# A change to a kernel

A Trainium2 kernel in raw Bass. Each change is traced through the code before it is run; then its result is given, and at the end why.

## The inputs

From the reference program:

~~~python
kernel_name = 'mk_hybrid_d1_jaxref_r8_3f8856'
~~~

The reference program's inputs, by name, type and shape:

~~~text
L0_attn_a_x: float32 [2, 1024, 128]
L0_attn_a_norm_w: float32 [128]
L0_attn_a_in_proj_w: float32 [512, 128]
L0_attn_a_conv_w: float32 [256, 1, 4]
L0_attn_a_conv_b: float32 [256]
L0_attn_a_x_proj_w: float32 [40, 256]
L0_attn_a_dt_proj_w: float32 [256, 8]
L0_attn_a_dt_proj_b: float32 [256]
L0_attn_a_A_log: float32 [256, 16]
L0_attn_a_D: float32 [256]
L0_attn_a_out_proj_w: float32 [128, 256]
L0_attn_b_norm_w: float32 [128]
L0_attn_b_in_proj_w: float32 [772, 128]
L0_attn_b_conv_w: float32 [512, 4]
L0_attn_b_conv_b: float32 [512]
L0_attn_b_dt_bias: float32 [4]
L0_attn_b_A_log: float32 [4]
L0_attn_b_D: float32 [4]
L0_attn_b_ssm_norm_w: float32 [256]
L0_attn_b_out_proj_w: float32 [128, 256]
L0_attn_b_post_norm_w: float32 [128]
L0_attn_b_gate_w: float32 [384, 128]
L0_attn_b_up_w: float32 [384, 128]
L0_attn_b_down_w: float32 [128, 384]
L0_ffn_gate_weight: float32 [8, 128]
L0_ffn_shared_gate_up: float32 [1876, 128]
L0_ffn_shared_down: float32 [128, 938]
L0_ffn_experts_gate_up: float32 [8, 1876, 128]
L0_ffn_experts_down: float32 [8, 128, 938]
~~~

## The kernel

This version passes the check below. Parts that the changes do not touch are left out, as marked.

~~~python
import itertools
from contextlib import ExitStack
import numpy as np
import concourse.bass as bass
from concourse import mybir
F32 = mybir.dt.float32
F32R = mybir.dt.float32r
I32 = mybir.dt.int32
ALU = mybir.AluOpType
ACT = mybir.ActivationFunctionType
AX = mybir.AxisListType
P = 128
BATCH, SEQ = 2, 1024
T = BATCH * SEQ
CH = 512
NCH = T // CH
# ... lines 17 to 30 left out
TOP = 2
TT = T // P
TILES = NI + 1
RING = 3
GATHERS = 8
SLOT_TILES = (TOP * T + EXPERTS * (P - 1)) // P
# ... lines 37 to 56 left out
def cols(c):
    return slice(c * CH, (c + 1) * CH)
def load_stage(k, d):
# ... lines 60 to 64 left out
    k.eye = k.sb("eye", [P, P])
    k.half = k.sb("half", [P, P])
    k.eps = k.sb("eps", [P, 4])
    k.ps = k.ctx.enter_context(nc.psum_tensor("ps", [P, 8, CH], F32))
# ... lines 69 to 87 left out
    with nc.Block() as block:
        @block.sync
        def _(sp):
            for c in range(NCH):
                sp.dma_start(k.x[:, cols(c)], d["xT"][:, cols(c)]).then_inc(k.x_loaded[c], 16)
                if c == 0:
                    sp.dma_start(k.eye[:, :], d["eye"]).then_inc(k.diagonal_loaded, 16)
# ... lines 95 to 138 left out
class Norm:
# ... lines 140 to 146 left out
    CENT, VAR = 4, 0
    def of_tensor(self, pe):
        k, nc = self.k, self.nc
        pe.wait_ge(k.cent_set, 1)
        def variance(c):
            pe.wait_ge(self.squared, c + 1)
            nc.tensor.matmul(k.ps[:, self.VAR + c, :], k.ones[:, :], self.sq_at(c), start=True, stop=True)\
                .then_inc(self.var_ready, 1)
        for c in range(NCH):
            if self.loaded is not None:
                pe.wait_ge(self.loaded[c], 16)
            nc.tensor.matmul(k.ps[:, self.CENT + c, :], k.cent[:, :], k.x[:, cols(c)], start=True, stop=True)\
# ... lines 159 to 162 left out
    def of_scalar(self, act):
        k, nc = self.k, self.nc
        def square(c):
            act.wait_ge(self.centred, c + 1)
            nc.scalar.activation(self.sq_at(c), k.ps[:, self.CENT + c, :], ACT.Square).then_inc(self.squared, 1)
        nc.scalar.preload_act_table_set(LOG_EXP)
        act.wait_ge(k.eps_set, 1)
        def joint(c):
            act.wait_ge(self.var_ready, c + 1)
            nc.scalar.activation(self.joint_at(c), k.ps[:, self.VAR + c, :], ACT.Ln, bias=self.small)\
# ... lines 173 to 175 left out
        def plain(c):
            nc.scalar.activation(self.plain_at(c), k.ps[:, self.VAR + c, :], ACT.Ln, bias=k.eps[:, 0:1])\
# ... lines 178 to 196 left out
    def keep_centred(self, dve, a, b):
        k, nc = self.k, self.nc
        for c in range(a, b):
            dve.wait_ge(self.squared, c + 1)
            nc.vector.tensor_copy(k.xn[:, cols(c)], k.ps[:, self.CENT + c, :]).then_inc(self.kept, 1)
    def scale(self, dve, a, b):
        k, nc = self.k, self.nc
        for c in range(a, b):
            dve.wait_ge(self.joint_ready, c + 1)
            nc.vector.tensor_tensor(self.place(c), k.ps[:, self.CENT + c, :], self.joint_at(c), ALU.mult)\
# ... lines 207 to 214 left out
def mixer_a_stage(k, d):
    nc, ps = k.nc, k.ps
# ... lines 217 to 232 left out
    RING = 4
# ... lines 234 to 278 left out
    with stage, nc.Block() as block:
        @block.sync
        def _(sp):
# ... lines 282 to 288 left out
            sp.dma_start(k.xn_rows[0:1, :], d["eye"][0:1, :]).then_inc(k.first_row, 16)
# ... lines 290 to 313 left out
        def _(pe):
# ... lines 315 to 397 left out
            def accumulate(m):
                g, n = divmod(m, NST)
                for f in range(FT):
# ... lines 401 to 407 left out
                    nc.tensor.matmul(ps[:, Y + f, :], k.eye[:, :], hc[:, s % WAITING, :],
# ... lines 409 to 439 left out
        def _(act):
            def both(v, c):
# ... lines 442 to 452 left out
            def softplus_exp(c):
                act.wait_ge(rest_done, (c + 1) * FT)
                nc.scalar.activation(both(du, c), both(du, c), ACT.Exp, scale=-1.0).then_inc(exp_done, 1)
            def softplus_log(c):
                act.wait_ge(exp_done, c + 1)
                nc.scalar.activation(both(du, c), both(du, c), ACT.Ln, bias=1.0).then_inc(log_done, 1)
# ... lines 459 to 479 left out
            def between(g, s):
# ... lines 481 to 489 left out
                if s == 9:
                    if c < NCH:
                        act.wait_ge(o_read, use(g, TAPS1) + 1)
                        nc.scalar.activation(both(u, c), both(u, c), ACT.Silu).then_inc(u_ready, 1)
# ... lines 494 to 497 left out
                    nc.scalar.activation(both(sz, g), both(sz, g), ACT.Silu).then_inc(z_ready, 1)
# ... lines 499 to 556 left out
        def _(dve):
# ... lines 558 to 567 left out
            def add(g):
                dve.wait_ge(o_ready, use(g + 1, PROJECT) + 1)
                dve.wait_ge(x_folded, g + 1)
                nc.vector.tensor_tensor(k.x[:, cols(g)], k.x[:, cols(g)], ps[:, O, :], ALU.add).then_inc(o_read, 1)
# ... lines 572 to 611 left out
            nc.vector.tensor_tensor(k.cent[:, :], k.eye[:, :], k.ones[:, :], ALU.subtract).then_inc(k.cent_set, 1)
# ... lines 613 to 627 left out
            for f in range(FT):
                nc.vector.tensor_scalar(skip[:, f, :], k.eye[:, :], k.vec[:, VA_D + f:VA_D + f + 1], None, ALU.mult)\
# ... lines 630 to 657 left out
        def _(pool):
            def both(v, c):
# ... lines 660 to 663 left out
            for half in range(2):
                if half:
                    pool.wait_ge(sel_set, 1)
                src = k.eye[32 * half:32 * half + 32, 32 * half:32 * half + NST]
# ... lines 668 to 682 left out
            def half_sequence(g):
                for s in range(STEPS):
# ... lines 685 to 696 left out
                    if g + 1 < NCH:
                        if s == 24:
                            pool.wait_ge(log_done, g + 2)
                            pool.wait_ge(o_read, use(g, DT1) + 1)
                            nc.gpsimd.tensor_tensor(both(delta, g + 1), both(delta, g + 1), both(du, g + 1), ALU.add)\
                                .then_inc(delta_ready, 1)
                        if s == 26:
                            pool.wait_ge(delta_ready, g + 2)
                            nc.gpsimd.tensor_tensor(both(du, g + 1), both(delta, g + 1), both(u, g + 1), ALU.mult)\
# ... lines 706 to 719 left out
def ffn_stage(k, d, which, tag, cleared, ready, out=None, logs=None, following=None):
    nc, ps = k.nc, k.ps
# ... lines 722 to 742 left out
    best, weights, slot_f, tiles_below, lane = [sb(n, [P, TOP, TT]) for n in
                                                "best weights slot_f tiles_below lane".split()]
    weight_hi, weight_lo = [sb(n, [P, TOP, TT], F32R) for n in ("weight_hi", "weight_lo")]
    total, upto, keep, more = [sb(n, [P, EXPERTS, TT]) for n in "total upto keep more".split()]
    tiles, tiles_upto = [sb(n, [P, EXPERTS]) for n in ("tiles", "tiles_upto")]
    past = sb("past", [1, SLOT_TILES, EXPERTS - 1])
    found = sb("found", [1, SLOT_TILES])
    H0 = HALVES[0]
    gates = work[:, 0:2 * H0].rearrange("p (h m) -> p h m", h=2)
    cross = work[:, 2 * H0:2 * H0 + 2 * P].rearrange("p (b m) -> p b m", b=2)
    xt = rounded[:, 2 * H0 + 2 * P:2 * H0 + 6 * P].rearrange("p (v b m) -> p v b m", v=2, b=2)
    tokens = work[:, :].rearrange("p (t m) -> p t m", m=P)
    PAIRS, SLOTS = TOP * TT, SLOT_TILES + 1
    spots = ring[:, RING - 1, 0:3 * PAIRS * SLOTS].rearrange("p (b w j) -> p b w j", b=PAIRS, w=3)
    passed = raw_ring[:, RING - 1, 3 * PAIRS * SLOTS:3 * PAIRS * SLOTS + PAIRS * (SLOTS + 1)]\
        .rearrange("p (b j) -> p b j", b=PAIRS)
    lanes = lane_rows[:, 0:PAIRS, :]
    both = rows[:, 0:PAIRS, :].rearrange("p (a t) m -> p a t m", a=TOP)
    x_loaded = k.gathered
    def gathered(j):
        before = len(range(j % GATHERS, SLOT_TILES, GATHERS))
        return 16 * (j // GATHERS + 1 + which * before)
    w_loaded = sems(" ".join(f"w_loaded{b}" for b in range(RING)))
    out_loaded = sems(" ".join(f"out_loaded{g}" for g in range(NCH)))
    plain_loaded, centred, squared, var_ready, log_done, rstd_ready, normed, x_high, x_low, logits_ready, tokens_turned, \
        tokens_copied, rows_stored, step, exp_ready, chosen_ready, counts_ready, spots_ready, found_ready, \
        source_ready, share_ready, table_ready, w_high, w_ready, g_ready, gu_ready, silu_done, prod_done, high_ready, \
        low_ready, summed, x_added, rest_zero, x_turned, xt_high, xt_low, gates_ready, ups_ready, gates_silu, \
        prods_ready, prods_turned, q_high, q_low, cross_ready, outs_ready, both_ready, tokens_ready, out_added, \
        stored = sems(
            "plain_loaded centred squared var_ready log_done rstd_ready normed x_high x_low logits_ready tokens_turned "
            "tokens_copied rows_stored router_step exp_ready chosen_ready counts_ready spots_ready found_ready "
            "source_ready share_ready table_ready w_high w_ready g_ready gu_ready silu_done prod_done high_ready "
            "low_ready summed x_added rest_zero x_turned xt_high xt_low gates_ready ups_ready gates_silu "
            "prods_ready prods_turned q_high q_low cross_ready outs_ready both_ready tokens_ready out_added "
            "stored")
    if following is not None:
        next_centred, next_squared, next_var, next_loaded, next_log = sems(
            "next_centred next_squared next_var next_loaded next_log")
    sent = k.outputs_sent
    sent_before = 16 * SLOT_TILES * which
# ... lines 784 to 792 stand in the diff
    done = 0 if logs is not None else ready
    CENT = (0, 1, 2, 3) if logs is None else (0, 1, 7, 4)
    VAR = (5, 6, 7, 4) if logs is None else (5, 6, 3, 1)
    def pace(q):
        return 0 if q <= 3 else 5 if q < 9 else 1 if q < PLAIN else 3
    plain_dn = prods[:, 1, :].rearrange("p (i m) -> p i m", i=TILES)
    def split(n):
        return max(0, n - PLAIN)
    L = EXPERTS
    N = TT * EXPERTS
    FOUND = 3 * N
    at = L + TT
    thresholds = k.fc[:, L:at]
    numbers = k.fc[0:1, at:at + SLOT_TILES]
    ring_steps = k.fc[0:1, at + SLOT_TILES:at + SLOT_TILES + EXPERTS - 1]
    at += SLOT_TILES + EXPERTS - 1
    edges = k.fc[:, at:at + SLOTS + 1]
    lane_numbers = k.fc[:, at + SLOTS + 1:]
    def sq(c):
        return norm_sq[:, c // 2, (c % 2) * CH:(c % 2 + 1) * CH]
    def rs(c):
        if c < ready:
            return logs[:, c, :]
        return norm_rs[:, c // 2, (c % 2) * CH:(c % 2 + 1) * CH]
    def gate_at(q, m):
        return prods[0:m, 0, (q % 2) * CH:(q % 2 + 1) * CH]
    def up_at(q, m):
        return ps[0:m, UPS[q % 3], :]
    def p_at(half, q, m):
        n = (q if q < NPRE else q + 2) % 4
        return half[0:m, n // 2, (n % 2) * CH:(n % 2 + 1) * CH]
    def k_of(i):
        return P if i < NI else TAIL
    def wide(v):
        return v[:, :].unsqueeze(2).to_broadcast([P, TT, EXPERTS])
    def down_of(ring, place):
        return ring[:, place, 2 * GW:EW].rearrange("p (i h m) -> p i h m", i=TILES, h=2)
    with stage, nc.Block(no_gpsimd_drain=True) as block:
        @block.sync
        def _(sp):
            def load_expert(n):
# ... lines 834 to 852 left out
            for n in range(RING + 1, EXPERTS + 1):
                at = 2 * SLOT_TILES + n - RING
                first = sp.value_load(table[0:1, at:at + 1], min_val=1, max_val=SLOT_TILES)
# ... lines 856 to 858 left out
            for g in range(NCH):
                for a in range(TOP):
                    r = a * T + g * CH
                    sp.dma_start(both[:, a, 4 * g:4 * g + 4, :],
                                 k.token_rows[r:r + CH, :].rearrange("(t p) m -> p t m", p=P))\
                        .then_inc(out_loaded[g], 16)
            if following is not None:
                sp.dma_start(following.w_in[:, :], d["w_inB"]).then_inc(next_loaded, 16)
                sp.dma_start(following.head_rows[:, :, :].rearrange("p a b -> p (a b)"), d["headsB"].partition_broadcast(P))\
                    .then_inc(next_loaded, 16)
                sp.dma_start(following.w_out[:, :, :], d["w_outB"]).then_inc(next_loaded, 16)
                sp.wait_ge(next_loaded, 48)
            if out is not None:
                for g in range(NCH):
                    sp.wait_ge(out_added, g + 1)
# ... lines 874 to 876 left out
        def _(pool):
# ... lines 878 to 922 left out
            for g in range(NCH):
                pool.wait_ge(out_loaded[g], 16 * TOP)
                part = slice(4 * g, 4 * g + 4)
                nc.gpsimd.tensor_tensor(both[:, 0, part, :], both[:, 0, part, :], both[:, 1, part, :], ALU.add)\
                    .then_inc(both_ready, 1)
        @block.tensor
        def _(pe):
            def centre(c):
                nc.tensor.matmul(ps[:, CENT[c], :], k.cent[:, :], k.x[:, cols(c)], start=True, stop=True)\
                    .then_inc(centred, 1)
            def variance(c):
                pe.wait_ge(squared, c - ready + 1)
                nc.tensor.matmul(ps[:, VAR[c], :], k.ones[:, :], sq(c), start=True, stop=True)\
# ... lines 936 to 943 left out
            def turn_tokens(c):
                if c:
                    pe.wait_ge(tokens_copied, c)
                for t in range(4):
                    last = nc.tensor.transpose(ps[:, XT, t * P:(t + 1) * P],
                                               k.xn[:, (4 * c + t) * P:(4 * c + t + 1) * P], k.eye[:, :])
# ... lines 950 to 954 left out
            def gate_up(q):
# ... lines 956 to 958 left out
                if logs is None and q == 1:
                    pe.wait_ge(normed, 1)
                if logs is not None and q == 1:
                    pe.wait_ge(log_done, 2)
                if logs is not None and q == 2:
# ... lines 964 to 983 left out
            def down(q):
# ... lines 985 to 987 left out
                if q == 2 * TILES:
                    pe.wait_ge(x_added, 1)
                if q < PLAIN:
                    pe.wait_ge(prod_done, q + 1)
                    nc.tensor.matmul(ps[:, SUMS[c], :], plain_dn[:, i, :], p_at(norm_sq, q, P),
# ... lines 993 to 995 left out
                product(ps[:, SUMS[c], :], k.sh_dn[:, i, 0, :], k.sh_dn[:, i, 1, :],
# ... lines 997 to 1010 left out
            def turn_products(j):
# ... lines 1012 to 1014 left out
                for i in range(TILES):
                    m = LAST_ROWS if i == NI and j else P
                    last = nc.tensor.transpose(ps[0:m, TR + i // 4, (i % 4) * P:(i % 4 + 1) * P],
                                               prods[:, j % 2, i * P:i * P + m], k.eye[:, :])
# ... lines 1019 to 1024 left out
            def down_tile(j):
# ... lines 1026 to 1029 left out
                for i in range(TILES):
                    a, w = slice(i * P, (i + 1) * P), 2 * GW + 2 * i * P
                    last = nc.tensor.matmul(ps[:, Y2, 0:2 * P], q_hi[:, j % 2, a], in_ring(place, w, w + 2 * P),
                                            start=(i == 0), stop=(i == NI), skip_group_check=True)
                    if i < NI:
                        nc.tensor.matmul(ps[:, Y2, 0:P], q_lo[:, j % 2, a], in_ring(place, w, w + P),
                                         start=False, stop=False, skip_group_check=True)
                last.then_inc(summed, 1)
            def turn_row(j):
# ... lines 1039 to 1041 left out
                if j == 0:
                    pe.wait_ge(x_added, 2)
                if j == 1:
                    pe.wait_ge(x_added, 3)
                nc.tensor.transpose(ps[:, XB if j else XB0, 0:P], rows[:, j, :], k.eye[:, :]).then_inc(x_turned, 1)
# ... lines 1047 to 1071 left out
                    down_tile(j - 2)
                turn_products(j - 1)
                place = expert_of(j)
                for half in range(2):
                    expert_half(j, place, half)
            for c in range(ready, NCH):
                centre(c)
            if logs is None:
                logits_of(0)
                variance(3)
            else:
                logits_of(0)
                variance(2)
                variance(3)
            turn_tokens(0)
            pe.wait_ge(k.shared_ready, 6)
            pe.wait_ge(plain_loaded, 16)
            for q in range(NPRE):
                gate_up(q)
                if q < 3:
                    logits_of(1 + q)
                if 0 < q < NCH:
                    turn_tokens(q)
                if q == COUNT:
                    count()
                if q == FIND:
                    find_tokens()
                if q == NPRE - 1:
                    turn_row(0)
                if q >= 2:
                    down(q - 2)
            down(NPRE - 2)
            first_tile()
            pe.wait_ge(share_ready, 1)
            for j in range(1, SLOT_TILES):
                tile(j)
            down_tile(SLOT_TILES - 2)
            turn_products(SLOT_TILES - 1)
            gate_up(NPRE)
            gate_up(NPRE + 1)
# ... lines 1112 to 1133 stand in the diff
                    nc.tensor.matmul(ps[:, NEXT_CENT[c], :], k.cent[:, :], k.x[:, cols(c)], start=True, stop=True)\
                        .then_inc(next_centred, 1)
                def variance_next(c):
                    pe.wait_ge(next_squared, c + 1)
# ... lines 1138 to 1143 stand in the diff
                variance_next(1)
                centre_next(3)
                variance_next(2)
                variance_next(3)
        @block.scalar
        def _(act):
            def square(c):
                act.wait_ge(centred, c + 1 - ready)
                nc.scalar.activation(sq(c), ps[:, CENT[c], :], ACT.Square).then_inc(squared, 1)
            def log(c):
                act.wait_ge(var_ready, c + 1 - ready)
                nc.scalar.activation(rs(c), ps[:, VAR[c], :], ACT.Ln, bias=k.eps[:, 0:1]).then_inc(log_done, 1)
            def rstd(c):
                if c >= ready:
                    act.wait_ge(log_done, c + 1 - ready)
                nc.scalar.activation(rs(c), rs(c), ACT.Exp, scale=-0.5).then_inc(rstd_ready, 1)
            def split_x(c):
                if c >= done:
                    act.wait_ge(normed, c + 1 - done)
                nc.scalar.activation(x_hi[:, cols(c)], k.xn[:, cols(c)], ACT.Copy).then_inc(x_high, 1)
            def copy_tokens(c):
                act.wait_ge(tokens_turned, c + 1)
                nc.scalar.activation(tokens[:, 4 * c:4 * c + 4, :].rearrange("p t m -> p (t m)"), ps[:, XT, :], ACT.Copy)\
                    .then_inc(tokens_copied, 1)
            def silu(q):
                m = k_of(q % TILES)
                act.wait_ge(g_ready, q + 1)
                if q >= 2:
                    act.wait_ge(prod_done, q - 1)
                nc.scalar.activation(gate_at(q, m), ps[0:m, G + q % 2, :], ACT.Silu).then_inc(silu_done, 1)
            def high(q):
                m = k_of(q % TILES)
                act.wait_ge(prod_done, q + 1)
                if 4 <= q < NPRE:
                    act.wait_ge(summed, q - 3)
                if q >= NPRE:
                    act.wait_ge(summed, SLOT_TILES + max(NPRE, q - 3))
                nc.scalar.activation(p_at(q_hi, q, m), up_at(q, m), ACT.Copy).then_inc(high_ready, 1)
            def evac(j):
                for half in range(2):
# ... lines 1184 to 1206 left out
            if logs is None:
# ... lines 1208 to 1221 left out
            if logs is None:
                copy_tokens(0)
                split_x(1)
            def exponentials():
                act.wait_ge(step, 2)
                nc.scalar.activation(prob[:, :, :], logit[:, :, :], ACT.Exp).then_inc(exp_ready, 1)
            for q in range(NPRE):
                if q == NPRE - 1:
                    high(q - 1)
                silu(q)
                if logs is not None and q == 0:
                    copy_tokens(0)
                    split_x(1)
                if q == 3:
                    exponentials()
                if PLAIN < q < NPRE - 1:
                    high(q - 1)
                if 0 < q < NCH:
                    copy_tokens(q)
                if q in (4, 8):
                    split_x(1 + q // 4)
            act.wait_ge(rows_stored, 16 * TOP * NCH)
            act.wait_ge(share_ready, 1)
            turned(0)
            high(NPRE - 1)
            for j in range(SLOT_TILES):
                tile(j)
            crossed(SLOT_TILES - 2)
            evac(SLOT_TILES - 1)
            silu(NPRE)
            crossed(SLOT_TILES - 1)
            for q in range(NPRE + 1, NQ):
                silu(q)
                high(q - 1)
            high(NQ - 1)
            if following is not None:
                def square_next(c):
                    act.wait_ge(next_centred, c + 1)
                    nc.scalar.activation(work[:, cols(c)], ps[:, NEXT_CENT[c], :], ACT.Square).then_inc(next_squared, 1)
                def log_next(c):
                    act.wait_ge(next_var, c + 1)
                    nc.scalar.activation(following.joint[:, cols(c)], ps[:, NEXT_VAR[c], :], ACT.Ln, bias=k.eps[:, 2:3])\
                        .then_inc(next_log, 1)
# ... lines 1265 to 1272 stand in the diff
                log_next(1)
                rstd_next(0)
                square_next(3)
                log_next(2)
                rstd_next(1)
                log_next(3)
                rstd_next(2)
                rstd_next(3)
        @block.vector
        def _(dve):
            count = [0]
            def then(ins):
                count[0] += 1
                ins.then_inc(step, 1)
            def settled():
                dve.wait_ge(step, count[0])
            def normalise(c):
                dve.wait_ge(rstd_ready, c + 1 - done)
                nc.vector.tensor_tensor(k.xn[:, cols(c)], k.xn[:, cols(c)] if c < ready else ps[:, CENT[c], :], rs(c), ALU.mult).then_inc(normed, 1)
            def x_rest(c):
                dve.wait_ge(x_high, c + 1)
                nc.vector.tensor_tensor(x_lo[:, cols(c)], k.xn[:, cols(c)], x_hi[:, cols(c)].bitcast(F32),
                                        ALU.subtract).then_inc(x_low, 1)
            def softmax():
                dve.wait_ge(logits_ready, NCH)
                logits = ps[:, R, 0:N].rearrange("p (t e) -> p t e", e=EXPERTS)
                then(nc.vector.tensor_reduce(top[:, :], logits, AX.X, ALU.max))
                settled()
                then(nc.vector.tensor_tensor(logit[:, :, :], logits, wide(top), ALU.subtract))
                then(nc.vector.memset(keep[:, :, :], 1.0))
                settled()
                then(nc.vector.memset(keep[:, :, 0:1], 0.0))
                dve.wait_ge(exp_ready, 1)
                then(nc.vector.tensor_reduce(den[:, :], prob[:, :, :], AX.X, ALU.add))
                settled()
                then(nc.vector.reciprocal(den[:, :], den[:, :]))
                settled()
                then(nc.vector.tensor_tensor(prob[:, :, :], prob[:, :, :], wide(den), ALU.mult))
            def choose(left, n):
                settled()
# ... lines 1313 to 1465 left out
                nc.vector.tensor_tensor(share[:, :], share[:, :], LO, ALU.add).then_inc(share_ready, 1)
            def product(q):
                c, i = divmod(q, TILES)
                m = k_of(i)
                dve.wait_ge(silu_done, q + 1)
                if i < NI:
                    dve.wait_ge(gu_ready, c * NI + i + 1)
                    up = up_at(q, m)
                else:
                    up = ps[UT:UT + TAIL, G + q % 2, :]
                if split(q - 2):
                    dve.wait_ge(low_ready, split(q - 2))
                if 4 <= q < PLAIN:
                    dve.wait_ge(summed, q - 3)
                to = p_at(norm_sq, q, m) if q < PLAIN else up_at(q, m)
                nc.vector.tensor_tensor(to, gate_at(q, m), up, ALU.mult).then_inc(prod_done, 1)
            def low(q):
                m = k_of(q % TILES)
                dve.wait_ge(high_ready, split(q + 1))
                nc.vector.tensor_tensor(p_at(q_lo, q, m), up_at(q, m), p_at(q_hi, q, m).bitcast(F32), ALU.subtract)\
                    .then_inc(low_ready, 1)
            def add(c):
                done = (c + 1) * TILES
                dve.wait_ge(summed, done if done <= NPRE else done + SLOT_TILES)
                nc.vector.tensor_tensor(k.x[:, cols(c)], k.x[:, cols(c)], ps[:, SUMS[c], :], ALU.add)\
                    .then_inc(x_added, 1)
            def evac(j):
                for half in range(2):
                    dve.wait_ge(q_high, 2 * j + half + 1)
                    n = CH - half * P
                    a = slice(half * CH, half * CH + n)
                    last = nc.vector.tensor_tensor(q_lo[:, j % 2, a], ps[:, TR + half, 0:n],
                                                   q_hi[:, j % 2, a].bitcast(F32), ALU.subtract)
                    if half:
                        a = slice(NI * P, TILES * P)
                        last = nc.vector.tensor_tensor(q_hi[UT:UT + TAIL, j % 2, a], ps[0:TAIL, TR + 1, n:CH],
                                                       q_hi[0:TAIL, j % 2, a].bitcast(F32), ALU.subtract)
                    last.then_inc(q_low, 1)
            def finish(j):
                dve.wait_ge(cross_ready, j + 1)
# ... lines 1506 to 1511 stand in the diff
                                        xt[:, 0, j % 2, :].bitcast(F32), ALU.subtract).then_inc(xt_low, 1)
            def tile(j):
                if j:
                    turned(j)
                if j >= 2:
                    finish(j - 2)
                if j >= 1:
                    evac(j - 1)
                for half in range(2):
                    if j == 0 and half:
                        add(2)
                    dve.wait_ge(gates_silu, 2 * j + half + 1)
                    dve.wait_ge(ups_ready, 2 * j + half + 1)
                    nc.vector.tensor_tensor(prods[:, j % 2, half * H0:half * H0 + HALVES[half]],
                                            gates[:, half, 0:HALVES[half]], ps[:, 2 * half + 1, 0:HALVES[half]],
                                            ALU.mult).then_inc(prods_ready, 1)
            if logs is None:
                x_rest(0)
                normalise(3)
            else:
                normalise(0)
                normalise(1)
                x_rest(0)
                normalise(2)
                normalise(3)
            routing = itertools.chain(route(), locate(), fill_table())
            for q in range(NPRE):
                if q == NPRE - 1:
                    low(q - 1)
                product(q)
                if PLAIN < q < NPRE - 1:
                    low(q - 1)
                if q == 3:
                    softmax()
                for _ in range(pace(q)):
                    next(routing, None)
                if q in (2, 8, 10):
                    x_rest(1 + q // 5)
                if q == SOURCES:
                    find_sources()
                if q in (11, 19):
                    add(q // 8 - 1)
            turned(0)
            low(NPRE - 1)
            dve.wait_ge(prod_done, NPRE)
            dve.wait_ge(summed, PLAIN)
            nc.vector.memset(prods[:, :, INTER:], 0.0).then_inc(rest_zero, 1)
            for j in range(SLOT_TILES):
                tile(j)
            finish(SLOT_TILES - 2)
            evac(SLOT_TILES - 1)
            product(NPRE)
            finish(SLOT_TILES - 1)
# ... lines 1565 to 1579 stand in the diff
                    nc.vector.tensor_copy(k.xn[:, cols(c)], ps[:, NEXT_CENT[c], :])
                for c in range(NCH):
                    keep_centred(c)
    return counters, spent
class Given:
    def __init__(self, k, ctx):
        sb = lambda name, shape: k.sb("b_" + name, shape, F32, ctx=ctx)
        self.joint = sb("xp", [P, T])
        self.w_in, self.w_out = sb("w_in", [P, 2 * DI + 2 * P + 4]), sb("w_out", [P, FT, P])
        self.head_rows = sb("head_rows", [P, 2, 4])
def mixer_b_stage(k, d, spent, logs, given):
    nc, ps = k.nc, k.ps
    stage = ExitStack()
    sb = lambda name, shape, dt=F32: k.sb("b_" + name, shape, dt, ctx=stage)
    sem = lambda name: k.sem("b_" + name)
    HEADS, HD = 4, 64
    MT = 3
    WC = 3 * MT * P
    PER_SEQ = SEQ // P
    DTW = 2 * DI + 2 * P
    xs = sb("xs", [P, FT, T])
    bc, bc_rounded = k.twin("b_bc", [P, 2, T], stage)
    bT, cT = bc[:, 0, :], bc[:, 1, :]
    sz, x_split = k.twin("b_sz", [P, FT, T], stage)
    y = sb("y", [P, FT, T])
    xp, w_in, head_rows, w_out = given.joint, given.w_in, given.head_rows, given.w_out
    raw_b = sb("raw_b", [P, T])
    shifted = sb("shifted", [P, 2, SEQ])
    dt, dt_log, dta, dt_end, e_end = [sb(n, [P, TT, HEADS]) for n in "dt dt_log dta dt_end e_end".split()]
    dta_hi, dta_lo = [sb(n, [P, TT, HEADS], F32R) for n in ("dta_hi", "dta_lo")]
    neg_a = sb("neg_a", [P, HEADS])
    one, later = [sb(n, [P, P], F32R) for n in ("one", "later")]
    steps_hi, steps_lo = [sb(n, [P, 2, HEADS, P], F32R) for n in ("steps_hi", "steps_lo")]
    toks = sb("toks", [P, 2, 3 * P])
    gram = sb("gram", [P, 2, P])
    mix, c_in = [sb(n, [P, 2, HEADS, P]) for n in ("mix", "c_in")]
    x_dt, x_end, state = [sb(n, [P, 2, HEADS, HD]) for n in ("x_dt", "x_end", "state")]
    kept = sb("kept", [P, HEADS, HD])
    sq = sb("sq", [P, FT, CH])
    rms = sb("rms", [P, NCH, CH])
    w_raw, w_lo = k.twin("b_w_lo", [P, WC], stage)
    w_hi = sb("w_hi", [P, WC], F32R)
    gate = sb("gate", [P, 2, CH])
    var_kept, scaled, plain_log, plain_ready, normed, weighed, out_weighed, masks_set, raw_kept, rot_ready, rot_read, shift_ready, conv_step, pool_conv, \
        silu_done, dt_ready, dt_step, a_ready, dta_ready, ends_ready, ends_done, dt_end_ready, steps_ready, d_ready, \
        e_ready, f_ready, tr_ready, decay_ready, into_ready, toks_ready, gram_ready, mix_ready, c_in_ready, x_dt_ready, \
        x_end_ready, y_summed, ds_ready, kept_ready, state_ready, yd_ready, yz_ready, squared, ms_ready, ms_saved = \
        [sem(n) for n in (
            "var_kept scaled plain_log plain_ready normed weighed out_weighed masks_set raw_kept rot_ready rot_read shift_ready conv_step pool_conv "
            "silu_done dt_ready dt_step a_ready dta_ready ends_ready ends_done dt_end_ready steps_ready d_ready "
            "e_ready f_ready tr_ready decay_ready into_ready toks_ready gram_ready mix_ready c_in_ready x_dt_ready "
            "x_end_ready y_summed ds_ready kept_ready state_ready yd_ready yz_ready squared ms_ready ms_saved").split()]
    raw_ready = [sem(f"raw_ready{i}") for i in range(3)]
    out_ready, log_done, rms_ready, out_scaled, res_done, x_folded, n_squared, n_ready, n_log, n_done, scaled_in, high_x, \
        low_x, mlp_loaded, mlp_weights, g_ready, u_ready, gate_done, prod_done, high_ready, \
        low_ready, tile_summed, x_added, next_ready, next_read = [sem("m_" + n) for n in (
            "out_ready log_done rms_ready out_scaled res_done x_folded n_squared n_ready n_log n_done scaled_in high_x "
            "low_x mlp_loaded mlp_weights g_ready u_ready gate_done prod_done high_ready "
# ... lines 1638 to 1644 stand in the diff
    U = (6, 7, 3)
    NEXT = 2
    ITEMS = NCH + 1 + NCH * FT
    NQ = NCH * MT
    PIECES = [slice(c * CH, (c + 1) * CH) for c in range(NCH - 1)]
    PIECES += [slice(T - CH, T - CH // 2), slice(T - CH // 2, T)]
    GATED, PAIR = (2, 4, 6, 7, 8), 2
    ALL = len(PIECES)
    def width(p):
        return PIECES[p].stop - PIECES[p].start
    MEAN, OUT = (M, M, M, S, Y), (M, M, M, TR, Y + 1)
    def mean_of(p):
        return ps[:, MEAN[p], 0:width(p)]
    def out_of(p):
        return ps[:, OUT[p], 0:width(p)]
    def y_half(g, f):
        return ps[:, Y + g % 2, f * PAIR * P:(f + 1) * PAIR * P]
    rms_flat = rms[:, :, :].rearrange("p c m -> p (c m)")
    def conv_of(j):
        return xs[:, j, :] if j < 2 else bT if j == 2 else cT
    def tap(j, shift):
        a = VB_TAPS + j * TAPS + TAPS - 1 - shift
        return k.vec[:, a:a + 1]
    def raw_at(i):
        return ps[:, RAW_BANK[i]:RAW_BANK[i] + 2, :].rearrange("p b m -> p (b m)")
    def read_by_act(n):
        return n + 1 if n < NCH else n
    def part_of_x(part, p):
        return x_split[:, part, PIECES[p]]
    def p_at(part, q):
        return bc_rounded[:, part, (q % 4) * CH:(q % 4 + 1) * CH]
    with stage, nc.Block() as block:
        @block.sync
        def _(sp):
            sp.dma_start(w_raw[:, 0:2 * MT * P], d["w_guB"]).then_inc(mlp_loaded, 16)
            sp.dma_start(w_raw[:, 2 * MT * P:], d["w_dnB"]).then_inc(mlp_loaded, 16)
            for used in spent:
                sp.sem_clear(used)
        @block.tensor
        def _(pe):
            def channel(i, b):
# ... lines 1686 to 1734 left out
            def chunk_inputs(c):
                ts = slice(c * P, (c + 1) * P)
# ... lines 1737 to 1748 left out
                nc.tensor.transpose(ps[:, TR, 0:P], xs[:, 0, ts], k.eye[:, :])
                nc.tensor.transpose(ps[:, TR, P:2 * P], xs[:, 1, ts], k.eye[:, :])
                nc.tensor.transpose(ps[:, TR, 2 * P:3 * P], bT[:, ts], k.eye[:, :]).then_inc(tr_ready, 1)
# ... lines 1752 to 1799 left out
            def down(q):
                c, i = divmod(q, MT)
                if i == 0 and c >= 2:
                    pe.wait_ge(x_added, c - 1)
# ... lines 1804 to 1806 left out
            def centre_next(c):
                pe.wait_ge(x_added, c + 1)
# ... lines 1809 to 1871 left out
            for q in range(2, NQ):
# ... lines 1873 to 1882 left out
            down(NQ - 2)
            down(NQ - 1)
        @block.scalar
        def _(act):
# ... lines 1887 to 1901 left out
            def silu_conv(b, i):
                at = slice(b * SEQ, (b + 1) * SEQ)
# ... lines 1904 to 1909 left out
                nc.scalar.activation(conv_of(j)[:, at], conv_of(j)[:, at], ACT.Silu,
# ... lines 1911 to 1957 left out
            def square_next(c):
                act.wait_ge(next_ready, 2 * c + 1)
                act.wait_ge(x_folded, c + 1)
                nc.scalar.activation(k.xn[:, cols(c)], ps[:, NEXT, :], ACT.Copy)
                nc.scalar.activation(y[:, 1, cols(c)], ps[:, NEXT, :], ACT.Square).then_inc(next_read, 1)
# ... lines 1963 to 2027 left out
            for q in range(NQ):
# ... lines 2029 to 2038 left out
                if q in (7, 10):
                    square_next(q // 10)
            high(NQ - 1)
# ... lines 2042 to 2046 left out
        def _(pool):
            def convolve(b):
                at = slice(b * SEQ, (b + 1) * SEQ)
                out = bT[:, at]
# ... lines 2051 to 2099 left out
        def _(dve):
            def convolve(i, b):
                j, at = CHANNELS[i], slice(b * SEQ, (b + 1) * SEQ)
                out, raw = conv_of(j)[:, at], raw_at(i)
# ... lines 2104 to 2131 left out
            def prepare(c):
                ts = slice(c * P, (c + 1) * P)
# ... lines 2134 to 2166 left out
            def gate_y(g):
                at = slice(g * PAIR * P, (g + 1) * PAIR * P)
                dve.wait_ge(y_summed, PAIR * (g + 1))
                for f in range(FT):
                    nc.vector.scalar_tensor_tensor(out=y_half(g, f), in0=xs[:, f, at],
                                                   scalar=k.vec[:, VB_D + f:VB_D + f + 1], in1=y_half(g, f),
                                                   op0=ALU.mult, op1=ALU.add).then_inc(yd_ready, 1)
                if g == 0:
                    dve.wait_ge(rot_read, ITEMS - 1)
                dve.wait_ge(yd_ready, (g + 1) * FT)
                nc.vector.tensor_tensor(y[:, :, at], ps[:, Y + g % 2, :].rearrange("p (f t) -> p f t", f=FT),
                                        sz[:, :, at], ALU.mult).then_inc(yz_ready, 1)
            def residual(p):
                dve.wait_ge(normed, NCH)
                dve.wait_ge(out_ready, p + 1)
                dve.wait_ge(rms_ready, p + 1)
                nc.vector.tensor_tensor(out_of(p), out_of(p), rms_flat[:, PIECES[p]], ALU.mult).then_inc(out_scaled, 1)
                dve.wait_ge(out_scaled, p + 1)
                nc.vector.tensor_tensor(k.xn[:, PIECES[p]], k.xn[:, PIECES[p]], out_of(p), ALU.add).then_inc(res_done, 1)
            def scale_in(p):
                dve.wait_ge(n_done, p + 1)
                nc.vector.tensor_tensor(xp[:, PIECES[p]], k.xn[:, PIECES[p]], raw_b[:, PIECES[p]], ALU.mult)\
                    .then_inc(scaled_in, 1)
            def low_of_x(p):
                dve.wait_ge(high_x, p + 1)
                nc.vector.tensor_tensor(part_of_x(1, p), xp[:, PIECES[p]], part_of_x(0, p).bitcast(F32), ALU.subtract)\
                    .then_inc(low_x, 1)
            def low(q):
                dve.wait_ge(high_ready, q + 1)
                nc.vector.tensor_tensor(p_at(1, q), ps[:, U[q % 3], :], p_at(0, q).bitcast(F32), ALU.subtract)\
                    .then_inc(low_ready, 1)
            def finish(c):
                dve.wait_ge(tile_summed, (c + 1) * MT)
                dve.wait_ge(x_folded, c + 1)
                nc.vector.tensor_tensor(k.x[:, cols(c)], k.x[:, cols(c)], ps[:, O + c % 2, :], ALU.add).then_inc(x_added, 1)
            def keep_variance(c):
                nc.vector.tensor_copy(rms[:, c, :], ps[:, VAR[c], :]).then_inc(var_kept, 1)
            nc.vector.tensor_scalar(w_in[:, :], w_in[:, :], k.vec[:, VB_NORM:VB_NORM + 1], (1.0 + 1e-6) ** -0.5,
                                    ALU.mult, ALU.mult).then_inc(weighed, 1)
            def scale(c):
# ... lines 2207 to 2218 stand in the diff
            convolve(2, 0)
            convolve(0, 1)
            decays()
            convolve(1, 1)
            convolve(2, 1)
            nc.vector.memset(state[:, 0, :, :], 0.0).then_inc(state_ready, 1)
            dve.wait_ge(ends_done, 2)
            nc.vector.tensor_tensor(dt_end[:, :, :].rearrange("p t h -> p (t h)"), dt[:, :, :].rearrange("p t h -> p (t h)"),
                                    ps[:, M, TT * HEADS:2 * TT * HEADS], ALU.mult).then_inc(dt_end_ready, 1)
            dve.wait_ge(dt_end_ready, 1)
            prepare(0)
            for c in range(TT):
                if c + 1 < TT:
                    prepare(c + 1)
                    if c in (6, 10, 14):
                        residual(c // 4 - 1)
                    next_state(c + 1)
                if c in (2, 6, 10):
                    gate_y(c // PAIR - 1)
                if c in (3, 7, 11, 13):
                    gate_y(c // PAIR)
                if c in (8, 12):
                    scale_in(c // 4 - 2)
                if c in (9, 13):
                    low_of_x(c // 4 - 2)
            gate_y(TT // PAIR - 1)
            residual(3)
            residual(4)
            scale_in(2)
            low_of_x(2)
            scale_in(3)
            scale_in(4)
            for q in range(NQ):
                dve.wait_ge(gate_done, q + 1)
                dve.wait_ge(u_ready, q + 1)
                nc.vector.tensor_tensor(ps[:, U[q % 3], :], gate[:, q % 2, :], ps[:, U[q % 3], :], ALU.mult)\
                    .then_inc(prod_done, 1)
                if q:
                    low(q - 1)
                if q in (0, 1):
# ... lines 2259 to 2261 left out
            low(NQ - 1)
            finish(NCH - 1)
def build(nc, d, out):
    ctx = ExitStack()
    with ctx:
# ... lines 2267 to 2272 left out
        f_counters, f_spent = ffn_stage(k, d, 0, "f", a_spent, NCH - 1, following=given)
# ... lines 2274 to 2279 left out
def layout(i):
# ... lines 2281 to 2290 left out
    m = {
        "xT": a("L0_attn_a_x").reshape(T, P).T,
        "vec": np.concatenate(vec, axis=1),
        "eye": np.eye(P, dtype=np.float32),
# ... lines 2295 to 2338 left out
~~~

## The check

Each version is built for the chip and then run in the instruction-level simulator with its race detector on. The run must end, and the outputs must be finite and agree with the reference within bounds. A version can fail by a data race, a semaphore race, a deadlock, NaN or inf, wrong values, a read of memory that it has not written, or a refusal by the build. The simulator fills memory that was never written with NaN and refuses most reads of bytes that still belong to an earlier tile.

## Change 1, to the kernel above

~~~diff
--- before.py
+++ after.py
@@ -784,9 +784,9 @@
     G, R, XT = 0, 6, 5
     UPS = (2, 3, 7)
     SUMS = (4, 5, 4, 4)
-    LAST = (5, 6, 5, 6)
+    LAST = (5, 6, 5)
     XB0, XB, TR, Y2 = 5, 4, 5, 7
-    NEXT_CENT, NEXT_VAR = (0, 1, 2, 3), (7, 4, 5, 6)
+    NEXT_CENT, NEXT_VAR = (0, 1, 2, 3), (7, 6, 5, 4)
     NQ = NCH * TILES
     LAST_ROWS = UT + 2
     PLAIN, COUNT, FIND, SOURCES = 19, 7, 20, 20
@@ -1112,22 +1112,26 @@
             down_tile(SLOT_TILES - 1)
             def turn_rows(g):
                 pe.wait_ge(both_ready, g + 1)
-                if g >= 2:
+                if g == 2:
                     pe.wait_ge(out_added, g - 1)
                 for t in range(4):
-                    last = nc.tensor.transpose(ps[:, LAST[g], t * P:(t + 1) * P], both[:, 0, 4 * g + t, :],
-                                               k.eye[:, :])
+                    at, rows_of = slice(t * P, (t + 1) * P), both[:, 0, 4 * g + t, :]
+                    if g < NCH - 1:
+                        last = nc.tensor.transpose(ps[:, LAST[g], at], rows_of, k.eye[:, :])
+                    else:
+                        last = nc.tensor.matmul(ps[:, SUMS[g], at], rows_of, k.eye[:, :], is_transpose=True,
+                                                start=False, stop=True, skip_group_check=True)
                 last.then_inc(tokens_ready, 1)
             for q in range(NPRE + 2, NQ):
                 gate_up(q)
-                if q == NQ - 1:
-                    turn_rows(0)
+                if q >= NQ - 2:
+                    turn_rows(q - (NQ - 2))
                 down(q - 2)
-            turn_rows(1)
             down(NQ - 2)
+            turn_rows(2)
             down(NQ - 1)
-            turn_rows(2)
-            turn_rows(3)
+            if following is None:
+                turn_rows(3)
             if following is not None:
                 def centre_next(c):
                     pe.wait_ge(out_added, c + 1)
@@ -1138,6 +1142,7 @@
                     nc.tensor.matmul(ps[:, NEXT_VAR[c], :], k.ones[:, :], work[:, cols(c)], start=True, stop=True)\
                         .then_inc(next_var, 1)
                 centre_next(0)
+                turn_rows(3)
                 centre_next(1)
                 variance_next(0)
                 centre_next(2)
@@ -1265,8 +1270,8 @@
                 def rstd_next(c):
                     act.wait_ge(next_log, c + 1)
                     nc.scalar.activation(following.joint[:, cols(c)], following.joint[:, cols(c)], ACT.Exp, scale=-0.5)
+                square_next(0)
                 nc.scalar.preload_act_table_set(LOG_EXP)
-                square_next(0)
                 square_next(1)
                 log_next(0)
                 square_next(2)
@@ -1506,6 +1511,10 @@
                 nc.vector.scalar_tensor_tensor(out=rows[:, j, :], in0=ps[:, Y2, 0:P], scalar=share[:, j:j + 1],
                                                in1=cross[:, j % 2, :], op0=ALU.mult, op1=ALU.add)\
                     .then_inc(outs_ready, 1)
+            def add_rows(g):
+                dve.wait_ge(tokens_ready, g + 1)
+                nc.vector.tensor_tensor(k.x[:, cols(g)], k.x[:, cols(g)], ps[:, LAST[g] if g < NCH - 1 else SUMS[g], :],
+                                        ALU.add).then_inc(out_added, 1)
             def turned(j):
                 dve.wait_ge(xt_high, j + 1)
                 nc.vector.tensor_tensor(xt[:, 1, j % 2, :], ps[:, XB if j else XB0, 0:P],
@@ -1565,15 +1574,11 @@
             for q in range(NPRE + 1, NQ):
                 product(q)
                 low(q - 1)
+                if q == NQ - 2:
+                    add_rows(0)
             low(NQ - 1)
-            for g in range(NCH):
-                if g == 2:
-                    add(NCH - 1)
-                dve.wait_ge(tokens_ready, g + 1)
-                if g == NCH - 1:
-                    dve.wait_ge(x_added, NCH)
-                nc.vector.tensor_tensor(k.x[:, cols(g)], k.x[:, cols(g)], ps[:, LAST[g], :], ALU.add)\
-                    .then_inc(out_added, 1)
+            for g in range(1, NCH):
+                add_rows(g)
             if following is not None:
                 def keep_centred(c):
                     dve.wait_ge(next_squared, c + 1)
@@ -1638,7 +1643,7 @@
             "low_ready tile_summed x_added next_ready next_read").split()]
     CHANNELS = (3, 0, 1)
     RAW_BANK = (0, 2, 6)
-    CENT, VAR = (0, 1, 2, 3), (7, 4, 5, 6)
+    CENT, VAR = (0, 1, 2, 3), (7, 6, 5, 4)
     ROT = 4
     Y, S, M, D, F, E, TR = 0, 2, 3, 4, 5, 6, 7
     G, O = 4, 0
@@ -2207,12 +2212,12 @@
                 nc.vector.tensor_tensor(xp[:, cols(c)], ps[:, CENT[c], :], xp[:, cols(c)], ALU.mult).then_inc(scaled, 1)
             scale(0)
             scale(1)
-            keep_variance(1)
+            keep_variance(3)
             keep_variance(2)
             scale(2)
             scale(3)
             keep_variance(0)
-            keep_variance(3)
+            keep_variance(1)
             convolve(0, 0)
             convolve(1, 0)
             dt_bias()
~~~

### Trace

1. The hunks in order:
   - Constants: `LAST` loses its fourth entry; `NEXT_VAR` becomes (7, 6, 5, 4).
   - PE `turn_rows`: g = 0, 1 move earlier, to q = NQ-2 and NQ-1. g = 2 goes after `down(NQ-2)`. g = 3 becomes `matmul(..., is_transpose=True, start=False)` into `SUMS[3]` = bank 4.
   - PE next norm: `turn_rows(3)` sits after `centre_next(0)`.
   - ACT: `square_next(0)` precedes the table preload.
   - DVE: `add_rows` is new; `add(NCH-1)` and the wait on `x_added` NCH are removed; `add_rows(0)` runs inside the q loop.
   - Mixer B: `VAR` and the `keep_variance` order.

2. Sizes. `evac` covers four blocks, then three, plus a tail. This gives NI = 7, TILES = 8, NQ = 32. NPRE's line is left out; 24 fits `add(2)` in `tile(0)` and `gate_up(NPRE)` opening chunk 3. The PE tail is then: gate_up(30), turn_rows(0), down(28), gate_up(31), turn_rows(1), down(29), down(30), turn_rows(2), down(31).

3. Are banks 5 and 6 free at q = 30 and 31? Their last use is `turn_products(SLOT_TILES - 1)` in TR = 5 and 6, read by ACT and DVE evac. PE then ran `down_tile(SLOT_TILES - 1)`, whose operand `q_lo` is produced by DVE evac, which waits `q_high`. The wait lines of `down_tile` are left out, but that consumption is unchanged and precedes gate_up(24). SUMS of chunk 3 is bank 4, gates use 0 and 1, ups use 2, 3 and 7. Nothing else occupies 5 or 6.

4. Bank 5 is reused by turn_rows(2). `if g == 2: pe.wait_ge(out_added, g - 1)` requires 1, which is add_rows(0), the reader of bank 5. It closes. turn_rows(1) has a bank of its own, and g = 3 lands in bank 4, so dropping the wait for g = 3 exposes no reader.

5. Can `add_rows(0)` on DVE block the loop? At q = 30 DVE does product(30), low(29), then waits `tokens_ready` 1.
   - That needs PE turn_rows(0), directly after gate_up(30), which product(30) already needed.
   - turn_rows(0) needs `both_ready` 1: Pool after `out_loaded[0]`, after the stores of the routed rows. The last row comes from `finish(SLOT_TILES-1)`, just after product(24).
   - low(29) needs high(29), after silu(30), which needs gate_up(30).
   - product(31) then needs gate_up(31), behind turn_rows(0) and down(28); down(28) needs low(28), done at q = 29.
   - down(30) needs low(30), which follows product(31); down(31) needs low(31) after the loop.

   No edge points back, so no cycle forms.

6. Does `turn_rows(3)` after `centre_next(0)` lock? centre_next(0) waits `out_added` 1, already given. add_rows(1) and add_rows(2) need only turn_rows(1) and (2). centre_next(1) waits 2, centre_next(2) waits 3, centre_next(3) waits 4; the last needs turn_rows(3), which PE issued before centre_next(1). With `following is None` the call comes right after down(31). Exactly one call occurs on either path.

7. Does turn_rows(3) add or overwrite? Chunk 3's `down` starts bank 4 and writes all 512 columns, so the written-bits are set there. The Trainium skill's PSUM page says a write without `first_mm` accumulates where the bit is set, and limits "never accumulates" to transposes of 1- or 2-byte elements. `both` and `k.eye` serve fp32 transposes already, so that exception does not cover this case. centre_next(0), in between, starts bank 0; its zero region is that bank only, so bank 4 keeps its bits. Operand order: `lhsT.T @ rhs` with rows_of and eye gives rows transposed, as needed. Bank 4 then holds the down sum plus the routed rows.

8. Are removed waits missed? `add(NCH-1)` waited `summed`; add_rows(3) waits `tokens_ready` 4, incremented by a matmul issued after down(31). The TensorE page states that MATMULs complete in program order, so the sum is finished. The old `x_added` NCH wait guarded a read of `k.x` after add(3), which no longer exists. `x_added` now ends at 3, and the printed PE waits ask for 1, 2 and 3. For g = 0..2, PE waited for those additions before these transposes, so `tokens_ready` orders the earlier DVE write of `k.x` too.

9. Bank hazards for the next norm:
   - centre_next(0), bank 0: silu(30) read it; PE passed down(30), which follows low(30), high(30), silu(31), silu(30).
   - centre_next(1), bank 1: the tail product(31) reads it; `out_added` 2 follows on DVE.
   - centre_next(3), bank 3: low(31) reads the tail product there; long finished.
   - variance_next(0), bank 7: low(29) is done.
   - variance_next(1), bank 6: add_rows(1) read it; centre_next(2) waited `out_added` 3 earlier on PE.
   - variance_next(2), bank 5, and variance_next(3), bank 4: both follow centre_next(3), which waited 4.

   Keeping the old `NEXT_VAR` would have put variance_next(1) in bank 4 before add_rows(3) read it; the new tuple prevents that.

10. ACT: square_next(0) writes `work[:, cols(0)]`, formerly gates. The last DVE reader of work is finish(SLOT_TILES-1), before add_rows(0), and `next_centred` 1 follows that. Square now runs before the explicit preload. The scalar page says a compiler pass places a load before activations that need one, and earlier code mixes functions without explicit loads. Order against the table affects time.

11. Mixer B: `VAR` equals `NEXT_VAR`, so each chunk's variance is read where it was written. The keep order by bank was 4, 5, 7, 6 and is now 4, 5, 7, 6, since chunk 3 sits in bank 4 and chunk 1 in bank 6. PE waits on `var_kept` counts therefore still free the same banks. The readers of `rms` by chunk are left out; the old order 1, 2, 0, 3 was not ascending either, which suits a wait for all four, but this is not shown.

12. Weighing: deadlock, bank reuse and counts all close. The riskiest new access is the fp32 transpose with `start=False` adding onto bank 4; the set bits from `down` and the later `tokens_ready` 4 close it. Residual risks are a builder rule on transposes without start and the unseen `rms` readers. The forecast is a pass.

Verdict before the run: it passes the check (chance of passing: 80 in 100).

### Result

The version passed the check. It also gave the right result on a Trainium2 chip.

## Why change 1 passed

A near version failed with a data race:

~~~text
PsumBankConflict: PSUM bank conflict (core 0): PE WRITE(ps) and the earlier DVE READ(ps) both use PSUM bank 4, partitions 0-31, and nothing orders them: the earlier instruction is DVE instruction #619 and engine PE is only synchronized with DVE instructions through #618.
Prior Instruction I-11843 : DVE TensorTensor wait:S[f_tokens_ready]>=4 out=[dt.float32@x_set+1536:[[2048, 128], [1, 512]]] in=[dt.float32@x_set+1536:[[2048, 128], [1, 512]], dt.float32@ps_set+2048:[[4096, 128], [1, 512]]] op=AluOpType.add  update:S[f_out_added]++1
[cut]
~~~

From that version to this one:

~~~diff
--- before.py
+++ after.py
@@ -787,5 +787,5 @@
     LAST = (5, 6, 5)
     XB0, XB, TR, Y2 = 5, 4, 5, 7
-    NEXT_CENT, NEXT_VAR = (0, 1, 2, 3), (7, 4, 5, 6)
+    NEXT_CENT, NEXT_VAR = (0, 1, 2, 3), (7, 6, 5, 4)
     NQ = NCH * TILES
     LAST_ROWS = UT + 2
@@ -1644,5 +1644,5 @@
     CHANNELS = (3, 0, 1)
     RAW_BANK = (0, 2, 6)
-    CENT, VAR = (0, 1, 2, 3), (7, 4, 5, 6)
+    CENT, VAR = (0, 1, 2, 3), (7, 6, 5, 4)
     ROT = 4
     Y, S, M, D, F, E, TR = 0, 2, 3, 4, 5, 6, 7
@@ -2213,10 +2213,10 @@
             scale(0)
             scale(1)
-            keep_variance(1)
+            keep_variance(3)
             keep_variance(2)
             scale(2)
             scale(3)
             keep_variance(0)
-            keep_variance(3)
+            keep_variance(1)
             convolve(0, 0)
             convolve(1, 0)
~~~

The place most likely to break is PSUM bank 4 at the end of the stage. `turn_rows(3)` adds the routed rows onto the `down` sum there, and `add_rows(3)` on DVE reads the bank before giving `out_added` 4.

PE then issues `centre_next(1)`, `variance_next(0)`, `centre_next(2)`, `variance_next(1)`, `centre_next(3)`. `centre_next(c)` waits `out_added` for c + 1, so before `variance_next(1)` PE has seen only 3.

In the near version `NEXT_VAR` was (7, 4, 5, 6), so that matmul wrote bank 4. The message names the DVE read at `ps_set+2048` (4 × 512, bank 4), waiting `f_tokens_ready` 4, as #619, with PE synchronized only through #618. The PE instruction is cut from the message, but with that tuple `variance_next(1)` is the only PE write to bank 4 printed after `turn_rows(3)` in this stage.

With (7, 6, 5, 4) chunk 1 writes bank 6, whose reader `add_rows(1)` gives `out_added` 2, below the 3 already waited for. Bank 4 goes to `variance_next(3)`, behind `centre_next(3)`, which waits 4. Mixer B's `VAR` and `keep_variance` calls follow the same permutation, keeping bank order 4, 5, 7, 6.

The rule comes from the message and the Trainium skill's PSUM page: two engines' accesses to one bank and quadrant must be ordered.

The trace in hindsight. Step 9 decided it: it placed variance banks 6, 5 and 4 after the `out_added` counts that free them, and bank 7 after low(29), and named the old tuple's hazard. One phrase there is false: "in bank 4 before add_rows(3) read it". The two were unordered, and the message lists the DVE read as the earlier one. The other counts agree on recount, including NQ = 32, the bank 4 offset and the keep order in step 11.

Step 3 is also wrong that the consumption in `down_tile(SLOT_TILES - 1)` precedes gate_up(24): PE issues `gate_up(NPRE)` and `gate_up(NPRE + 1)` before that call. It does precede gate_up(26), and so `turn_rows(0)` at q = 30, which is all the step needs. Step 2 inferred NPRE = 24 from its uses, since its line is left out. Steps 3 and 11 rested on unseen waits in `down_tile` and on unseen `rms` readers. The result settles the doubt in step 12 about a builder rule on `start=False` transposes, and the simulator and chip runs both gave right values with the fp32 transpose onto bank 4 (step 7).

To carry over. When an accumulator's last read moves to a different PSUM bank, recheck every later PE write to that bank against the semaphore count PE has already waited for, chunk by chunk, and rename the bank's downstream readers to match.
